# A change to a kernel

A Trainium2 kernel in Tile for eight cores. Each change is traced through the code before it is run; then its result is given, and at the end why.

## The inputs

From the reference program:

~~~python
kernel_name = 'mk_prb_d1_jaxref_r8_197b30'
_drawn_inputs = setup_float32
def setup_float32(seed: int=0):
    np.random.seed(seed)
    _w = jnp.asarray
    def _L0_attn_setup():
        import jax, jax.numpy as jnp
        import numpy as np
        import math
        HIDDEN = 128
        HEADS = 16
        HEAD_DIM = HIDDEN // HEADS
        key = jax.random.key(0)
        ks = jax.random.split(key, 7)
        B, S = (2, 256)
        scale = 1.0 / math.sqrt(HIDDEN)
        return {'x': jax.random.normal(ks[0], (B, S, HIDDEN), dtype=jnp.float32), 'Wq': jax.random.normal(ks[1], (HIDDEN, HIDDEN), dtype=jnp.float32) * scale, 'Wk': jax.random.normal(ks[2], (HIDDEN, HIDDEN), dtype=jnp.float32) * scale, 'Wv': jax.random.normal(ks[3], (HIDDEN, HIDDEN), dtype=jnp.float32) * scale, 'Wo': jax.random.normal(ks[4], (HIDDEN, HIDDEN), dtype=jnp.float32) * scale, 'quantum_phase': jax.random.normal(ks[5], (HEADS, HEAD_DIM), dtype=jnp.float32), 'quantum_amplitude': jnp.ones((HEADS, HEAD_DIM), dtype=jnp.float32)}
    _L0_attn_in = _L0_attn_setup()
    def _L0_ffn_setup():
        import jax, jax.numpy as jnp
        import numpy as np
        TOP_K = 2
        key = jax.random.key(0)
        k1, k2, k3, k4 = jax.random.split(key, 4)
        B, S, H, F, E = (2, 256, 128, 352, 8)
        hidden_states = jax.random.normal(k1, (B, S, H), dtype=jnp.float32)
        wqkv = jax.random.normal(k2, (3 * E, H), dtype=jnp.float32) * 0.02
        w1 = jax.random.normal(k3, (E, 2 * F, H), dtype=jnp.float32) * 0.02
        w2 = jax.random.normal(k4, (E, H, F), dtype=jnp.float32) * 0.02
        return {'hidden_states': hidden_states, 'wqkv': wqkv, 'w1': w1, 'w2': w2}
    _L0_ffn_in = _L0_ffn_setup()
    _d = {'L0_attn_x': _L0_attn_in['x'], 'L0_attn_Wq': _L0_attn_in['Wq'], 'L0_attn_Wk': _L0_attn_in['Wk'], 'L0_attn_Wv': _L0_attn_in['Wv'], 'L0_attn_Wo': _L0_attn_in['Wo'], 'L0_attn_quantum_phase': _L0_attn_in['quantum_phase'], 'L0_attn_quantum_amplitude': _L0_attn_in['quantum_amplitude'], 'L0_ffn_wqkv': _L0_ffn_in['wqkv'], 'L0_ffn_w1': _L0_ffn_in['w1'], 'L0_ffn_w2': _L0_ffn_in['w2']}
    _x0 = _d['L0_attn_x']
    _d['L0_attn_x'] = jax.random.normal(jax.random.fold_in(jax.random.key(0), 1), (1, 2048, 128), dtype=_x0.dtype)
    del _x0
    return _d
def setup_float32(seed=0):
    import zlib
    import numpy as np
    out = dict(_drawn_inputs(seed))
    spreads = {'L0_attn_quantum_amplitude': (1.0, 0.6)}
    factors = {'L0_attn_Wq': 3.564,
     'L0_attn_Wk': 3.18,
     'L0_attn_quantum_phase': 3.175,
     'L0_ffn_wqkv': 8.0,
     'L0_ffn_w1': 8.0,
     'L0_ffn_w2': 8.0}
    for name, (base, spread) in spreads.items():
        noise = np.random.default_rng([zlib.crc32(name.encode()), seed]).standard_normal(out[name].shape)
        drawn = base * np.exp(spread * noise) if base else spread * noise
        out[name] = jnp.asarray(drawn.astype(out[name].dtype))
    for name, factor in factors.items():
        out[name] = (out[name] * factor).astype(out[name].dtype)
    return out
def setup_inputs():
    return {k: jnp.asarray(v).astype(jnp.bfloat16) for k, v in setup_float32(0).items()}
~~~

## The kernel

This version passes the check below.

~~~python
import contextlib
import math
import numpy as np
import ml_dtypes
import concourse.bass as bass
import concourse.tile as tile
from concourse import mybir
F32 = mybir.dt.float32
F16 = mybir.dt.float16
BF = mybir.dt.bfloat16
I32 = mybir.dt.int32
OP = mybir.AluOpType
AF = mybir.ActivationFunctionType
AX = mybir.AxisListType
CORES = ("core_a", "core_b", "hbm")
ALL = [list(range(8))]
S = 2048
T = 16
OFF = 64.0
MS = 64.0
def input_shard_spec():
    return {
        "L0_attn_Wq": (None, CORES),
        "L0_attn_Wk": (None, CORES),
        "L0_attn_Wv": (None, CORES),
        "L0_attn_quantum_phase": (CORES, None),
        "L0_attn_quantum_amplitude": (CORES, None),
        "L0_ffn_w1": (CORES, None, None),
        "L0_ffn_w2": (CORES, None, None),
    }
NB, NP = 8, 8
def bc(ap, axis, n):
    a = ap.unsqueeze(axis)
    shape = list(a.shape)
    shape[axis] = n
    return a.to_broadcast(shape)
def kernel(tc: tile.TileContext, ins: dict, outs: list) -> None:
    nc = tc.nc
    x = ins["L0_attn_x"]
    out = outs[0]
    w1, w2, wqkv = ins["L0_ffn_w1"], ins["L0_ffn_w2"], ins["L0_ffn_wqkv"]
    Wo = ins["L0_attn_Wo"]
    tok = (np.arange(128)[:, None] * T + np.arange(T)[None, :]).astype(np.float64)
    ang = 2 * np.pi * tok / S
    sel_np = np.zeros((128, 18))
    for g in range(4):
        for d in range(9):
            sel_np[32 * g + d, 9 * (g % 2) + d] = 1.0
    tri_np = np.broadcast_to(np.tril(np.ones((8, 8)), -1).reshape(1, 64), (128, 64))
    c32_np = np.concatenate([np.cos(ang), np.sin(ang), np.eye(128), sel_np, tri_np], 1).astype(np.float32)
    sh = np.zeros((128, 128))
    sh[(np.arange(128) + 1) % 128, np.arange(128)] = 1.0
    c16_np = np.concatenate([
        np.eye(128).astype(ml_dtypes.bfloat16).view(np.uint16),
        (np.eye(128) - 1.0 / 128).astype(ml_dtypes.bfloat16).view(np.uint16),
        np.eye(128).astype(np.float16).view(np.uint16),
        sh.astype(np.float16).view(np.uint16)], 1).view(ml_dtypes.bfloat16)
    d32 = nc.inline_tensor(c32_np, name="c_f32")
    d16 = nc.inline_tensor(c16_np, name="c_b16")
    ET = mybir.EngineType
    with contextlib.ExitStack() as es:
        P = es.enter_context(tc.sbuf_pool(name="main", bufs=1))
        WK = es.enter_context(tc.sbuf_pool(name="work", bufs=2))
        PS = es.enter_context(tc.psum_pool(name="psS", bufs=2))
        PA = es.enter_context(tc.psum_pool(name="psA", bufs=1))
        PM = es.enter_context(tc.psum_pool(name="psM", bufs=3))
        es.enter_context(tc.manual_schedule(engines={ET.PE, ET.Activation, ET.DVE, ET.SP}))
        def misc(shape, dt):
            return PM.tile(shape, dt, name="m", tag="m")
        xs = P.tile([128, T + 2, 128], BF, name="xs")
        xv = x.rearrange("o (p t) h -> (o p) t h", t=T)
        ph = P.tile([128, 16], BF, name="ph")
        am = P.tile([128, 16], BF, name="am")
        c16 = P.tile([128, 512], BF, name="c16")
        c32 = P.tile([128, 242], F32, name="c32")
        wn = P.tile([128, 3, 16], BF, name="wn")
        nc.scalar.dma_start(out=ph[:], in_=ins["L0_attn_quantum_phase"].rearrange("h d -> (h d)").partition_broadcast(128))
        nc.scalar.dma_start(out=c16[:], in_=d16[:])
        nc.scalar.dma_start(out=am[:], in_=ins["L0_attn_quantum_amplitude"].rearrange("h d -> (h d)").partition_broadcast(128))
        for q in range(4):
            nc.sync.dma_start(out=xs[:, 4 * q:4 * q + 4, :], in_=xv[:, 4 * q:4 * q + 4, :])
        for i, n in enumerate(("q", "k", "v")):
            nc.gpsimd.dma_start(out=wn[:, i, :], in_=ins["L0_attn_W" + n][:, :])
        pid = nc.sync.partition_id()
        nc.sync.dma_start(out=xs[:, T:T + 2, :], in_=xv[:, bass.ds(pid * 2, 2), :])
        xo = xs[:, T:T + 2, :]
        nc.sync.dma_start(out=c32[:], in_=d32[:])
        w1n = P.tile([88, 8, 128], BF, name="w1n")
        w2n = P.tile([128, 352], BF, name="w2n")
        nc.sync.dma_start(out=w1n[:], in_=w1[0, :, :].rearrange("(c p) h -> p c h", p=88))
        nc.sync.dma_start(out=w2n[:], in_=w2[0, :, :])
        wr = P.tile([24, 128], BF, name="wr")
        nc.sync.dma_start(out=wr[:], in_=wqkv[:, :])
        wo = P.tile([128, 128], BF, name="wo")
        nc.sync.dma_start(out=wo[:], in_=Wo[:, :])
        idb, cmat, idh, shm = c16[:, 0:128], c16[:, 128:256], c16[:, 256:384].bitcast(F16), c16[:, 384:512].bitcast(F16)
        cs = c32[:, 0:32].rearrange("p (a t) -> p a t", a=2)
        idf, sel, tri = c32[:, 32:160], c32[:, 160:178], c32[:, 178:242].rearrange("p (a b) -> p a b", a=8)
        KN = P.tile([128, T, 2, 32], F16, name="KN")
        QN = P.tile([128, T, 2, 2, 32], F16, name="QN")
        V = P.tile([128, T, 2, 32], F16, name="V")
        KS = P.tile([128, 2, 32], F16, name="KS")
        WS = P.tile([128, 1088], BF, name="WS")
        U32 = mybir.dt.uint32
        flat = lambda t: t[:].rearrange("p t h d -> p (t h d)").bitcast(U32)
        nc.vector.memset(flat(KN), 0)
        nc.vector.memset(QN[:].rearrange("p t r h d -> p (t r h d)").bitcast(U32), 0)
        nc.vector.memset(KS[:].rearrange("p h d -> p (h d)").bitcast(U32), 0)
        nc.vector.memset(KN[:, :, :, 0:1], MS)
        nc.gpsimd.memset(flat(V), 0)
        nc.gpsimd.memset(V[:, :, :, 8:9], 1.0)
        nc.gpsimd.memset(WS[96:128, 960:1088], 0.0)
        nc.scalar.preload_act_table(AF.Sin)
        mo = P.tile([128, 4, 16], F32, name="mo")
        RND = 1.5 * 2.0 ** 23
        nc.vector.tensor_scalar(mo[:, 0, :], ph[:], 1.0 / (2 * math.pi), 0.25, OP.mult, OP.add)
        nc.vector.tensor_scalar(mo[:, 1, :], mo[:, 0, :], RND, -RND, OP.add, OP.add)
        nc.vector.tensor_tensor(mo[:, 2, :], mo[:, 0, :], mo[:, 1, :], OP.subtract)
        nc.scalar.activation(mo[:, 3, :], mo[:, 2, :], AF.Sin, scale=6.283185)
        xT = P.tile([128, T, 128], BF, name="xT")
        st = P.tile([128, T + 2, 6], F32, name="st")
        def xq(q, eng):
            pt = misc([128, 4, 128], BF)
            for t in range(4):
                nc.tensor.transpose(pt[:, t, :], xs[:, 4 * q + t, :], idb)
            eng(xT[:, 4 * q:4 * q + 4, :], pt[:])
        def stats(t0, t1):
            for t in range(t0, t1):
                nc.vector.bn_stats(st[:, t, :], xs[:, t, :])
        nc.scalar.preload_act_table(AF.Sqrt)
        xq(0, nc.scalar.copy)
        stats(0, 4)
        xq(1, nc.scalar.copy)
        stats(4, 8)
        mod2 = P.tile([128, 2, 16], F32, name="mod2")
        nc.vector.scalar_tensor_tensor(mod2[:, 0, :], mo[:, 3, :], 8.0 ** -0.25, am[:], OP.mult, OP.mult)
        nc.vector.scalar_tensor_tensor(mod2[:, 1, :], mo[:, 3, :], 2.0 ** -0.5, am[:], OP.mult, OP.mult)
        xq(2, nc.scalar.copy)
        psw = misc([128, 3, 16], F32)
        nc.tensor.matmul(psw[:].rearrange("p a b -> p (a b)"), lhsT=cmat, rhs=wn[:].rearrange("p a b -> p (a b)"), start=True, stop=True)
        wc = P.tile([128, 48], F16, name="wc")
        nc.vector.tensor_tensor(wc[:, 0:32].rearrange("p (a b) -> p a b", a=2), psw[:, 0:2, :], bc(mod2[:, 0, :], 1, 2), OP.mult)
        nc.vector.tensor_tensor(wc[:, 32:48], psw[:, 2, :], mod2[:, 1, :], OP.mult)
        xq(3, nc.scalar.copy)
        stats(8, 18)
        wt = PS.tile([128, 2, 1024], BF, name="wt", tag="s")
        pj = PS.tile([128, T, 64], F32, name="pj", tag="s")
        for t in range(T):
            nc.tensor.matmul(pj[:, t, 0:48], lhsT=xT[:, t, :], rhs=wc[:], start=True, stop=True)
        kq = P.tile([128, T, 16], F32, name="kq")
        nc.scalar.activation(kq[:], pj[:, :, 16:32], AF.Square)
        T2 = T + 2
        va = P.tile([128, 5, T2], F32, name="va")
        nc.vector.tensor_tensor(va[:, 0, :], st[:, :, 1], st[:, :, 4], OP.subtract)
        nc.vector.tensor_tensor(va[:, 1, :], st[:, :, 2], st[:, :, 5], OP.add)
        nc.vector.scalar_tensor_tensor(va[:, 2, :], va[:, 0, :], 0.25, va[:, 0, :], OP.mult, OP.mult)
        nc.vector.tensor_scalar(va[:, 1, :], va[:, 1, :], 1.0 / 128, 1e-5, OP.mult, OP.add)
        nc.vector.tensor_tensor(va[:, 3, :], va[:, 1, :], va[:, 2, :], OP.add)
        nc.vector.reciprocal(va[:, 4, :], va[:, 3, :])
        rs = P.tile([128, T2], F32, name="rs")
        nc.scalar.activation(rs[:], va[:, 4, :], AF.Sqrt)
        nc.scalar.preload_act_table(AF.Exp)
        n2 = P.tile([128, T, 2], F32, name="n2")
        nm = P.tile([128, 2], F32, name="nm")
        oh = P.tile([128, T, 2], F32, name="oh")
        nc.vector.tensor_reduce(n2[:], kq[:].rearrange("p t (h d) -> p t h d", h=2), AX.X, OP.add)
        nc.vector.tensor_tensor(n2[:], n2[:], bc(va[:, 4, 0:T], 2, 2), OP.mult)
        nc.vector.tensor_reduce(nm[:], n2[:].rearrange("p t h -> p h t"), AX.X, OP.max)
        nc.vector.tensor_tensor(oh[:], n2[:], bc(nm[:], 1, T), OP.is_equal)
        ab = P.tile([128, 2, T], F32, name="ab")
        nc.vector.tensor_tensor(ab[:], cs, bc(rs[:, 0:T], 1, 2), OP.mult)
        def rot(dst, c0, t0, n):
            for a in range(2):
                nc.vector.tensor_tensor(dst[:, t0:t0 + n, :, 1 + 8 * a:9 + 8 * a],
                                        pj[:, t0:t0 + n, c0:c0 + 16].rearrange("p t (h d) -> p t h d", h=2),
                                        bc(bc(ab[:, a, t0:t0 + n], 2, 2), 3, 8), OP.mult)
        def qrot(t0, n):
            rot(QN[:, :, 0], 0, t0, n)
            nc.vector.tensor_copy(QN[:, t0:t0 + n, 1], QN[:, t0:t0 + n, 0])
        qrot(0, 2)
        rot(KN, 16, 0, T)
        kp = P.tile([128, T, 2, 16], F16, name="kp")
        nc.vector.tensor_tensor(kp[:], KN[:, :, :, 1:17], bc(oh[:], 3, 16), OP.mult)
        with nc.allow_low_precision(reason="one-hot sum"):
            nc.vector.tensor_reduce(KS[:, :, 1:17], kp[:].rearrange("p t h d -> p h d t"), AX.X, OP.add)
        def qxpose(dst, t0, eng):
            pt = misc([128, 2, 128], F16)
            for t in range(2):
                nc.tensor.transpose(pt[:, t, :], QN[:, t0 + t].rearrange("p r h d -> p (r h d)"), idh)
            eng(dst, pt[:])
        QT1 = {}
        def qt1(b):
            QT1[b] = WK.tile([128, 2, 128], F16, name="qt1", tag="qt1")
            qxpose(QT1[b][:], 2 * b, nc.scalar.copy if b == 0 else nc.vector.tensor_copy)
        qt1(0)
        for c in range(8):
            nc.tensor.transpose(wt[:, 0, 88 * c:88 * c + 88], w1n[:, c, :], idb[0:88, 0:88])
        for c in range(3):
            n = 96 if c == 2 else 128
            nc.tensor.transpose(wt[0:n, 1, 128 * c:128 * c + 128], w2n[:, 128 * c:128 * c + n], idb)
        WA = P.tile([128, 8, 1088], BF, name="WA")
        def share(dst, src, pat="R p f -> S p R f"):
            with tc.collective(replica_groups=ALL, shared_outs=[dst], sems=1) as cc:
                (recv,) = cc.sems
                inc = cc.remote_dma_broadcast_einops(dst, src, remote_sem=recv, repeat=pat)
                cc.wait_inc(recv, inc, acquire=[dst])
        KT = P.tile([128, 8, 128], F16, name="KT")
        for i in range(2):
            pt = misc([128, 4, 128], F16)
            for j in range(4):
                jp = 4 * i + j
                nc.tensor.transpose(pt[:, j, :], KN[:, 2 * jp:2 * jp + 2, :, :].rearrange("p t h d -> p (t h d)"), idh)
            nc.scalar.copy(KT[:, 4 * i:4 * i + 4, :], pt[:])
        nc.scalar.copy(WS[:, 0:704], wt[:, 0, 0:704])
        nc.scalar.copy(WS[:, 704:960], wt[:, 1, 0:256])
        nc.scalar.copy(WS[0:96, 960:1088], wt[0:96, 1, 256:384])
        share(WA[:], WS[:])
        KST = P.tile([128, 2, 128], F16, name="KST")
        nc.gpsimd.memset(KST[:].rearrange("p h c -> p (h c)").bitcast(U32), 0)
        pt = misc([128, 128], F16)
        nc.tensor.transpose(pt[0:64, :], KS[:].rearrange("p h d -> p (h d)"), idh)
        for h in range(2):
            nc.vector.tensor_copy(KST[32 * h:32 * h + 32, h, :], pt[32 * h:32 * h + 32, :])
        q2s = {}
        def submax(b):
            ps = misc([128, 2, 2, 128], F32)
            for t in range(2):
                nc.tensor.matmul(ps[:, t].rearrange("p h c -> p (h c)"), lhsT=QT1[b][:, t, :], rhs=KST[:].rearrange("p h c -> p (h c)"), start=True, stop=True)
            sm = WK.tile([128, 2, 2], F32, name="sm", tag="sm")
            nc.vector.tensor_reduce(sm[:], ps[:], AX.X, OP.max)
            nc.vector.tensor_scalar(QN[:, 2 * b:2 * b + 2, :, :, 0], bc(sm[:], 2, 2), OFF, -1.0 / MS, OP.add, OP.mult)
        def q2make(b):
            q2s[b] = WK.tile([128, 2, 128], F16, name="qt2", tag="qt2")
            qxpose(q2s[b][:], 2 * b, nc.vector.tensor_copy)
        submax(0)
        qrot(2, 14)
        q2make(0)
        vr = P.tile([128, T + 1, 16], F16, name="vr")
        nc.vector.tensor_tensor(vr[:, 0:T, :], pj[:, :, 32:48], bc(rs[:, 0:T], 2, 16), OP.mult)
        def vmake():
            psv = misc([128, 16], F32)
            nc.tensor.matmul(psv[:], lhsT=shm, rhs=vr[:, 0, :], start=True, stop=True)
            nc.vector.tensor_copy(vr[:, T, :], psv[:])
            for h in range(2):
                nc.vector.tensor_tensor(V[:, :, h, 0:8], vr[:, 0:T, 8 * h:8 * h + 8], vr[:, 1:T + 1, 8 * h:8 * h + 8], OP.add)
        xno = P.tile([128, 2, 128], F32, name="xno")
        mo2 = P.tile([128, 2], F32, name="mo2")
        xT32 = P.tile([128, 2, 128], F32, name="xT32")
        xTb = P.tile([128, 256], BF, name="xTb")
        wrT = P.tile([128, 24], F32, name="wrT")
        mx = P.tile([128, 2, 24], F32, name="mx")
        pe = P.tile([128, 2, 8, 8], F32, name="pe")
        pm = P.tile([128, 2, 8], F32, name="pm")
        den = P.tile([128, 2, 8], F32, name="den")
        lg = P.tile([128, 2, 8], F32, name="lg")
        rk = P.tile([128, 2, 8, 8], F32, name="rk")
        rq = P.tile([128, 2, 8, 8], F32, name="rq")
        mk = P.tile([128, 2, 8], F32, name="mk")
        top = P.tile([128, 2], F32, name="top")
        cden = P.tile([128, 2], F32, name="cden")
        cw = P.tile([128, 2, 8], F32, name="cw")
        def own_xn():
            nc.vector.tensor_tensor(mo2[:], st[:, T:T2, 1], st[:, T:T2, 4], OP.add)
            nc.vector.tensor_scalar(mo2[:], mo2[:], 0.5, None, OP.mult)
            for t in range(2):
                nc.vector.tensor_scalar(xno[:, t, :], xo[:, t, :], mo2[:, t:t + 1], rs[:, T + t:T + t + 1], OP.subtract, OP.mult)
        def own_xT():
            pt = misc([128, 2, 128], F32)
            for t in range(2):
                nc.tensor.transpose(pt[:, t, :], xno[:, t, :], idf)
            nc.vector.tensor_copy(xT32[:], pt[:])
            nc.vector.tensor_copy(xTb[:], xT32[:].rearrange("p t c -> p (t c)"))
            pt = misc([128, 24], BF)
            nc.tensor.transpose(pt[:], wr[:], idb[0:24, 0:24])
            nc.vector.tensor_copy(wrT[:], pt[:])
        def router1():
            pr = misc([128, 2, 24], F32)
            for t in range(2):
                nc.tensor.matmul(pr[:, t, :], lhsT=xT32[:, t, :], rhs=wrT[:], start=True, stop=True)
            nc.vector.tensor_copy(mx[:], pr[:])
            nc.vector.tensor_tensor(pe[:], bc(mx[:, :, 0:8], 3, 8), bc(mx[:, :, 8:16], 2, 8), OP.mult)
            nc.vector.tensor_reduce(pm[:], pe[:], AX.X, OP.max)
            nc.vector.tensor_tensor(pe[:], pe[:], bc(pm[:], 3, 8), OP.subtract)
        def router2():
            nc.scalar.activation(pe[:], pe[:], AF.Exp)
        def router3():
            nc.vector.tensor_reduce(den[:], pe[:], AX.X, OP.add)
            nc.vector.reciprocal(den[:], den[:])
            nc.vector.tensor_tensor(pe[:], pe[:], bc(den[:], 3, 8), OP.mult)
            nc.vector.tensor_tensor(pe[:], pe[:], bc(mx[:, :, 16:24], 2, 8), OP.mult)
            nc.vector.tensor_reduce(lg[:], pe[:], AX.X, OP.add)
            nc.vector.tensor_tensor(rk[:], bc(lg[:], 2, 8), bc(lg[:], 3, 8), OP.is_equal)
            nc.vector.tensor_tensor(rk[:], rk[:], bc(tri, 1, 2), OP.mult)
            nc.vector.tensor_tensor(rq[:], bc(lg[:], 2, 8), bc(lg[:], 3, 8), OP.is_gt)
            nc.vector.tensor_tensor(rk[:], rk[:], rq[:], OP.add)
            nc.vector.tensor_reduce(mk[:], rk[:], AX.X, OP.add)
            nc.vector.tensor_scalar(mk[:], mk[:], 2.0, None, OP.is_lt)
            nc.vector.tensor_reduce(top[:], lg[:], AX.X, OP.max)
            nc.vector.tensor_tensor(lg[:], lg[:], bc(top[:], 2, 8), OP.subtract)
        def router4():
            nc.scalar.activation(lg[:], lg[:], AF.Exp)
        def router5():
            nc.vector.tensor_tensor(lg[:], lg[:], mk[:], OP.mult)
            nc.vector.tensor_reduce(cden[:], lg[:], AX.X, OP.add)
            nc.vector.reciprocal(cden[:], cden[:])
            nc.vector.scalar_tensor_tensor(cw[:], lg[:], 0.5, bc(cden[:], 2, 8), OP.mult, OP.mult)
        base = P.tile([128, T, 128], BF, name="base")
        evy = P.tile([128, 8, 2, 128], BF, name="evy")
        ysend = P.tile([128, 2, 128], BF, name="ysend")
        yacc = P.tile([128, 2, 128], F32, name="yacc")
        F = {}
        def h1(dst, e, off, n):
            nc.tensor.matmul(dst, lhsT=WA[:, e, off:off + n], rhs=xTb[:], start=True, stop=True)
        def f_pe1a(e):
            pa = misc([128, 2, 256], F32)
            for c in range(2):
                h1(pa[:, c, :], e, 128 * c, 128)
            F[e] = dict(pa=pa)
        def f_pe1b(e):
            p2 = misc([128, 2, 256], F32)
            h1(p2[0:96, 0, :], e, 256, 96)
            h1(p2[0:96, 1, :], e, 608, 96)
            F[e]["p2"] = p2
        def f_act1(e):
            f = F[e]
            f["th"] = WK.tile([128, 3, 256], F32, name="th", tag="th")
            nc.scalar.activation(f["th"][:, 0:2, :], f["pa"][:], AF.Tanh, scale=0.5)
        def f_act2(e):
            f = F[e]
            nc.scalar.activation(f["th"][0:96, 2, :], f["p2"][0:96, 0, :], AF.Tanh, scale=0.5)
        def f_dve1a(e):
            f = F[e]
            f["u"] = WK.tile([128, 3, 256], F32, name="u", tag="u")
            f["he"] = WK.tile([128, 3, 256], BF, name="he", tag="he")
            nc.vector.scalar_tensor_tensor(f["u"][:, 0:2, :], f["th"][:, 0:2, :], 1.0, f["pa"][:], OP.add, OP.mult)
        def f_dve1b(e):
            f = F[e]
            u, th, p2 = f["u"], f["th"], f["p2"]
            nc.vector.scalar_tensor_tensor(u[0:96, 2, :], th[0:96, 2, :], 1.0, p2[0:96, 0, :], OP.add, OP.mult)
            nc.vector.tensor_tensor(f["he"][0:96, 2, :], u[0:96, 2, :], p2[0:96, 1, :], OP.mult)
        def f_pe2(e):
            pg = misc([128, 2, 256], F32)
            for c in range(2):
                h1(pg[:, c, :], e, 352 + 128 * c, 128)
            F[e]["pg"] = pg
        def f_dve2(e):
            f = F[e]
            nc.vector.tensor_tensor(f["he"][:, 0:2, :], f["u"][:, 0:2, :], f["pg"][:], OP.mult)
        def f_pe3(e):
            he = F[e]["he"]
            py = misc([128, 2, 128], F32)
            for t in range(2):
                for c in range(3):
                    n = 96 if c == 2 else 128
                    nc.tensor.matmul(py[:, t, :], lhsT=he[0:n, c, 128 * t:128 * t + 128], rhs=WA[0:n, e, 704 + 128 * c:832 + 128 * c], start=(c == 0), stop=(c == 2))
            F[e]["py"] = py
        def f_dve3(e):
            py = F[e]["py"]
            for t in range(2):
                if e == 0:
                    nc.vector.tensor_scalar(yacc[:, t, :], py[:, t, :], cw[:, t, e:e + 1], None, OP.mult)
                else:
                    dst = ysend if e == 7 else yacc
                    nc.vector.scalar_tensor_tensor(dst[:, t, :], py[:, t, :], cw[:, t, e:e + 1], yacc[:, t, :], OP.mult, OP.add)
        def ffn_share():
            share(evy[:].rearrange("p r t c -> p r (t c)"), ysend[:].rearrange("p t c -> p (t c)"))
            nc.gpsimd.tensor_tensor(base[:], evy[:].rearrange("p r t c -> p (r t) c"), xs[:, 0:T, :], OP.add)
        NS = NB * NP
        pts, o = {}, {}
        acc = PA.tile([128, 2, 256], F32, name="acc")
        def scores(i):
            b, k, par = i // NP, i % NP // 2, i % 2
            sc = PS.tile([128, 2, 2, 256], F32, name="sc", tag="s")
            for jj in range(2):
                for h in range(2):
                    g = 2 * par + h
                    nc.tensor.matmul(sc[:, h, jj, :], lhsT=KT[32 * g:32 * g + 32, 2 * k + jj, :], rhs=q2s[b][32 * g:32 * g + 32].rearrange("p t c -> p (t c)"), start=True, stop=True)
            return sc
        def expo(i, sc):
            pt = WK.tile([128, 2, 2, 256], BF, name="pt", tag="pt", bufs=6)
            nc.scalar.activation(pt[:], sc[:], AF.Exp)
            pts[i] = pt
        def pv2(i):
            b, k = i // NP, i % NP // 2
            for jj in range(2):
                for par in range(2):
                    for h in range(2):
                        g = 2 * par + h
                        nc.tensor.matmul(acc[32 * g:32 * g + 32, b % 2, :], lhsT=V[:, 2 * (2 * k + jj) + par, h, :], rhs=pts[i + par][:, h, jj, :], start=(k + jj == 0), stop=(k == NP // 2 - 1 and jj == 1))
        def fin1(b):
            oT = WK.tile([128, 256], F32, name="oT", tag="oT")
            nc.vector.tensor_copy(oT[:], acc[:, b % 2, :])
            o[b] = [oT]
        def fin2(b):
            oT = o[b][0]
            nat = misc([128, 2, 2, 9], F32)
            for t in range(2):
                nc.tensor.matmul(nat[:, t].rearrange("p h d -> p (h d)"), lhsT=oT[:, 128 * t:128 * t + 128], rhs=sel, start=True, stop=True)
            rl = WK.tile([128, 2, 2], F32, name="rl", tag="rl")
            nc.vector.reciprocal(rl[:], nat[:, :, :, 8])
            on = WK.tile([128, 2, 2, 8], F16, name="on", tag="on")
            nc.vector.tensor_tensor(on[:], nat[:, :, :, 0:8], bc(rl[:], 3, 8), OP.mult)
            o[b].append(on)
        def fin3(b):
            on = o[b][1]
            po = misc([16, 2, 128], F16)
            for t in range(2):
                nc.tensor.transpose(po[:, t, :], on[:, t].rearrange("p h d -> p (h d)"), idh)
            osend = WK.tile([16, 256], F16, name="osend", tag="osend")
            nc.vector.tensor_copy(osend[:], po[:].rearrange("p t c -> p (t c)"))
            ev = P.tile([128, 256], F16, name=f"ev{b}")
            share(ev[:], osend[:], "R p f -> S (R p) f")
            o[b].append(ev)
        def fin4(b):
            ev = o[b][2]
            pf = misc([128, 2, 128], F32)
            for t in range(2):
                nc.tensor.matmul(pf[:, t, :], lhsT=ev[:, 128 * t:128 * t + 128], rhs=wo[:], start=True, stop=True)
            ot = WK.tile([128, 2, 128], BF, name="ot", tag="ot")
            nc.vector.tensor_tensor(ot[:], pf[:], base[:, 2 * b:2 * b + 2, :], OP.add)
            nc.sync.dma_start(out=out.rearrange("o (p t) h -> (o p) t h", t=T)[:, 2 * b:2 * b + 2, :], in_=ot[:])
        C = {i: [] for i in range(NS + 8)}
        A = {i: [] for i in range(NS + 8)}
        M = {i: [] for i in range(NS + 8)}
        def at(d, i, f, *a):
            d[i].append((f, a))
        for b in range(1, NB):
            i = NP * (b - 1)
            at(M, i + 1, qt1, b)
            at(M, i + 3, submax, b)
            at(M, i + 5, q2make, b)
        at(A, 0, vmake)
        at(A, 1, own_xn)
        at(M, 3, own_xT)
        at(M, 5, router1)
        at(A, 7, router2)
        at(A, 7, router3)
        at(A, 9, router4)
        at(A, 9, router5)
        seq = [(f_pe1a, 0), (f_pe1b, 0), (f_pe2, 0)]
        for e in range(1, 8):
            seq += [(f_pe1a, e), (f_pe3, e - 1), (f_pe1b, e), (f_pe2, e)]
        seq += [None, (f_pe3, 7)]
        P0, NPR = 6, 18
        for k, it in enumerate(seq):
            if it is None:
                continue
            f, e = it
            i = 2 * (P0 + k * NPR // len(seq)) + 1
            at(M, i, f, e)
            for g in {f_pe1a: [f_act1, f_dve1a], f_pe1b: [f_act2, f_dve1b], f_pe2: [f_dve2], f_pe3: [f_dve3]}[f]:
                at(A, i + 1, g, e)
        yl = 2 * (P0 + (len(seq) - 1) * NPR // len(seq)) + 2
        at(A, yl, ffn_share)
        for b in range(NB - 1):
            at(M, NP * b + 9, fin1, b)
            at(M, NP * b + 11, fin2, b)
            at(M, NP * b + 13, fin3, b)
        for b in range(6):
            at(M, yl + 11 + 2 * b, fin4, b)
        def run(d, i):
            for f, a in d.get(i, []):
                f(*a)
        for i in range(NS):
            sc = scores(i)
            run(C, i)
            expo(i, sc)
            run(A, i)
            if i % 2:
                if i >= 3:
                    pv2(i - 3)
                run(M, i)
        pv2(NS - 2)
        fin1(7)
        fin2(7)
        fin3(7)
        for i in range(NS, NS + 8):
            run(A, i)
            run(M, i)
        fin4(6)
        fin4(7)
~~~

## The check

Each version is built for the chip and then run in the instruction-level simulator with its race detector on. The run must end, and the outputs must be finite and agree with the reference within bounds. A version can fail by a data race, a semaphore race, a deadlock, NaN or inf, wrong values, a read of memory that it has not written, or a refusal by the build. The simulator fills memory that was never written with NaN and refuses most reads of bytes that still belong to an earlier tile. Tile gives a tile its slot at its first write; tiles of one tag take their slots in the order in which the code first writes them, while other ready work may be reordered; a deadlock over slots is found when the kernel is built.

## Change 1, to the kernel above

~~~diff
--- before.py
+++ after.py
@@ -57,33 +57,35 @@
         sh.astype(np.float16).view(np.uint16)], 1).view(ml_dtypes.bfloat16)
     d32 = nc.inline_tensor(c32_np, name="c_f32")
     d16 = nc.inline_tensor(c16_np, name="c_b16")
+    dsel = nc.inline_tensor(np.eye(T, dtype=np.float32), name="c_own")
     ET = mybir.EngineType
     with contextlib.ExitStack() as es:
         P = es.enter_context(tc.sbuf_pool(name="main", bufs=1))
         WK = es.enter_context(tc.sbuf_pool(name="work", bufs=2))
         PS = es.enter_context(tc.psum_pool(name="psS", bufs=2))
         PA = es.enter_context(tc.psum_pool(name="psA", bufs=1))
-        PM = es.enter_context(tc.psum_pool(name="psM", bufs=3))
+        PM = es.enter_context(tc.psum_pool(name="psM", bufs=1))
+        PF = es.enter_context(tc.psum_pool(name="psF", bufs=2))
         es.enter_context(tc.manual_schedule(engines={ET.PE, ET.Activation, ET.DVE, ET.SP}))
         def misc(shape, dt):
             return PM.tile(shape, dt, name="m", tag="m")
-        xs = P.tile([128, T + 2, 128], BF, name="xs")
+        def fbank(shape, dt):
+            return PF.tile(shape, dt, name="f", tag="f")
+        xs = P.tile([128, T, 128], BF, name="xs")
         xv = x.rearrange("o (p t) h -> (o p) t h", t=T)
         ph = P.tile([128, 16], BF, name="ph")
         am = P.tile([128, 16], BF, name="am")
         c16 = P.tile([128, 512], BF, name="c16")
         c32 = P.tile([128, 242], F32, name="c32")
         wn = P.tile([128, 3, 16], BF, name="wn")
+        nc.scalar.dma_start(out=c16[:], in_=d16[:])
         nc.scalar.dma_start(out=ph[:], in_=ins["L0_attn_quantum_phase"].rearrange("h d -> (h d)").partition_broadcast(128))
-        nc.scalar.dma_start(out=c16[:], in_=d16[:])
-        nc.scalar.dma_start(out=am[:], in_=ins["L0_attn_quantum_amplitude"].rearrange("h d -> (h d)").partition_broadcast(128))
+        nc.scalar.preload_act_table(AF.Sin)
         for q in range(4):
             nc.sync.dma_start(out=xs[:, 4 * q:4 * q + 4, :], in_=xv[:, 4 * q:4 * q + 4, :])
         for i, n in enumerate(("q", "k", "v")):
             nc.gpsimd.dma_start(out=wn[:, i, :], in_=ins["L0_attn_W" + n][:, :])
-        pid = nc.sync.partition_id()
-        nc.sync.dma_start(out=xs[:, T:T + 2, :], in_=xv[:, bass.ds(pid * 2, 2), :])
-        xo = xs[:, T:T + 2, :]
+        nc.scalar.dma_start(out=am[:], in_=ins["L0_attn_quantum_amplitude"].rearrange("h d -> (h d)").partition_broadcast(128))
         nc.sync.dma_start(out=c32[:], in_=d32[:])
         w1n = P.tile([88, 8, 128], BF, name="w1n")
         w2n = P.tile([128, 352], BF, name="w2n")
@@ -93,6 +95,11 @@
         nc.sync.dma_start(out=wr[:], in_=wqkv[:, :])
         wo = P.tile([128, 128], BF, name="wo")
         nc.sync.dma_start(out=wo[:], in_=Wo[:, :])
+        pid = nc.sync.partition_id()
+        xo = P.tile([128, 2, 128], BF, name="xo")
+        nc.sync.dma_start(out=xo[:], in_=xv[:, bass.ds(pid * 2, 2), :])
+        own = P.tile([128, 2, T], F32, name="own")
+        nc.sync.dma_start(out=own[:], in_=dsel[bass.ds(pid * 2, 2), :].partition_broadcast(128))
         idb, cmat, idh, shm = c16[:, 0:128], c16[:, 128:256], c16[:, 256:384].bitcast(F16), c16[:, 384:512].bitcast(F16)
         cs = c32[:, 0:32].rearrange("p (a t) -> p a t", a=2)
         idf, sel, tri = c32[:, 32:160], c32[:, 160:178], c32[:, 178:242].rearrange("p (a b) -> p a b", a=8)
@@ -110,7 +117,6 @@
         nc.gpsimd.memset(flat(V), 0)
         nc.gpsimd.memset(V[:, :, :, 8:9], 1.0)
         nc.gpsimd.memset(WS[96:128, 960:1088], 0.0)
-        nc.scalar.preload_act_table(AF.Sin)
         mo = P.tile([128, 4, 16], F32, name="mo")
         RND = 1.5 * 2.0 ** 23
         nc.vector.tensor_scalar(mo[:, 0, :], ph[:], 1.0 / (2 * math.pi), 0.25, OP.mult, OP.add)
@@ -118,71 +124,80 @@
         nc.vector.tensor_tensor(mo[:, 2, :], mo[:, 0, :], mo[:, 1, :], OP.subtract)
         nc.scalar.activation(mo[:, 3, :], mo[:, 2, :], AF.Sin, scale=6.283185)
         xT = P.tile([128, T, 128], BF, name="xT")
-        st = P.tile([128, T + 2, 6], F32, name="st")
-        def xq(q, eng):
-            pt = misc([128, 4, 128], BF)
+        st = P.tile([128, T, 6], F32, name="st")
+        def xq(q):
+            pt = fbank([128, 4, 128], BF)
             for t in range(4):
                 nc.tensor.transpose(pt[:, t, :], xs[:, 4 * q + t, :], idb)
-            eng(xT[:, 4 * q:4 * q + 4, :], pt[:])
+            nc.scalar.copy(xT[:, 4 * q:4 * q + 4, :], pt[:])
         def stats(t0, t1):
             for t in range(t0, t1):
                 nc.vector.bn_stats(st[:, t, :], xs[:, t, :])
-        nc.scalar.preload_act_table(AF.Sqrt)
-        xq(0, nc.scalar.copy)
+        xq(0)
+        xq(1)
         stats(0, 4)
-        xq(1, nc.scalar.copy)
-        stats(4, 8)
         mod2 = P.tile([128, 2, 16], F32, name="mod2")
-        nc.vector.scalar_tensor_tensor(mod2[:, 0, :], mo[:, 3, :], 8.0 ** -0.25, am[:], OP.mult, OP.mult)
-        nc.vector.scalar_tensor_tensor(mod2[:, 1, :], mo[:, 3, :], 2.0 ** -0.5, am[:], OP.mult, OP.mult)
-        xq(2, nc.scalar.copy)
+        nc.gpsimd.tensor_tensor(mod2[:, 0, :], mo[:, 3, :], am[:], OP.mult)
+        nc.gpsimd.tensor_scalar(mod2[:, 1, :], mod2[:, 0, :], 2.0 ** -0.5, None, OP.mult)
+        nc.gpsimd.tensor_scalar(mod2[:, 0, :], mod2[:, 0, :], 8.0 ** -0.25, None, OP.mult)
+        stats(4, 10)
+        xq(2)
         psw = misc([128, 3, 16], F32)
         nc.tensor.matmul(psw[:].rearrange("p a b -> p (a b)"), lhsT=cmat, rhs=wn[:].rearrange("p a b -> p (a b)"), start=True, stop=True)
         wc = P.tile([128, 48], F16, name="wc")
         nc.vector.tensor_tensor(wc[:, 0:32].rearrange("p (a b) -> p a b", a=2), psw[:, 0:2, :], bc(mod2[:, 0, :], 1, 2), OP.mult)
         nc.vector.tensor_tensor(wc[:, 32:48], psw[:, 2, :], mod2[:, 1, :], OP.mult)
-        xq(3, nc.scalar.copy)
-        stats(8, 18)
+        xq(3)
+        stats(10, 16)
+        nc.scalar.preload_act_table(AF.Sqrt)
         wt = PS.tile([128, 2, 1024], BF, name="wt", tag="s")
         pj = PS.tile([128, T, 64], F32, name="pj", tag="s")
         for t in range(T):
             nc.tensor.matmul(pj[:, t, 0:48], lhsT=xT[:, t, :], rhs=wc[:], start=True, stop=True)
         kq = P.tile([128, T, 16], F32, name="kq")
         nc.scalar.activation(kq[:], pj[:, :, 16:32], AF.Square)
-        T2 = T + 2
-        va = P.tile([128, 5, T2], F32, name="va")
+        for c in range(8):
+            nc.tensor.transpose(wt[:, 0, 88 * c:88 * c + 88], w1n[:, c, :], idb[0:88, 0:88])
+        for c in range(3):
+            n = 96 if c == 2 else 128
+            nc.tensor.transpose(wt[0:n, 1, 128 * c:128 * c + 128], w2n[:, 128 * c:128 * c + n], idb)
+        va = P.tile([128, 5, T], F32, name="va")
         nc.vector.tensor_tensor(va[:, 0, :], st[:, :, 1], st[:, :, 4], OP.subtract)
         nc.vector.tensor_tensor(va[:, 1, :], st[:, :, 2], st[:, :, 5], OP.add)
         nc.vector.scalar_tensor_tensor(va[:, 2, :], va[:, 0, :], 0.25, va[:, 0, :], OP.mult, OP.mult)
         nc.vector.tensor_scalar(va[:, 1, :], va[:, 1, :], 1.0 / 128, 1e-5, OP.mult, OP.add)
         nc.vector.tensor_tensor(va[:, 3, :], va[:, 1, :], va[:, 2, :], OP.add)
         nc.vector.reciprocal(va[:, 4, :], va[:, 3, :])
-        rs = P.tile([128, T2], F32, name="rs")
+        rs = P.tile([128, T], F32, name="rs")
         nc.scalar.activation(rs[:], va[:, 4, :], AF.Sqrt)
         nc.scalar.preload_act_table(AF.Exp)
         n2 = P.tile([128, T, 2], F32, name="n2")
         nm = P.tile([128, 2], F32, name="nm")
         oh = P.tile([128, T, 2], F32, name="oh")
         nc.vector.tensor_reduce(n2[:], kq[:].rearrange("p t (h d) -> p t h d", h=2), AX.X, OP.add)
-        nc.vector.tensor_tensor(n2[:], n2[:], bc(va[:, 4, 0:T], 2, 2), OP.mult)
+        nc.vector.tensor_tensor(n2[:], n2[:], bc(va[:, 4, :], 2, 2), OP.mult)
         nc.vector.tensor_reduce(nm[:], n2[:].rearrange("p t h -> p h t"), AX.X, OP.max)
         nc.vector.tensor_tensor(oh[:], n2[:], bc(nm[:], 1, T), OP.is_equal)
         ab = P.tile([128, 2, T], F32, name="ab")
-        nc.vector.tensor_tensor(ab[:], cs, bc(rs[:, 0:T], 1, 2), OP.mult)
+        nc.vector.tensor_tensor(ab[:], cs, bc(rs[:], 1, 2), OP.mult)
         def rot(dst, c0, t0, n):
             for a in range(2):
                 nc.vector.tensor_tensor(dst[:, t0:t0 + n, :, 1 + 8 * a:9 + 8 * a],
                                         pj[:, t0:t0 + n, c0:c0 + 16].rearrange("p t (h d) -> p t h d", h=2),
                                         bc(bc(ab[:, a, t0:t0 + n], 2, 2), 3, 8), OP.mult)
-        def qrot(t0, n):
-            rot(QN[:, :, 0], 0, t0, n)
+        rot(QN[:, :, 0], 0, 0, 2)
+        ks = P.tile([128, T, 2, 8], F32, name="ks")
+        kr = P.tile([128, 2, 8], F32, name="kr")
+        oa = P.tile([128, 2, 2, T], F32, name="oa")
+        ar = P.tile([128, 2, 2], F32, name="ar")
+        cn = P.tile([128, 2], F32, name="cn")
+        nc.vector.tensor_tensor(ks[:], pj[:, :, 16:32].rearrange("p t (h d) -> p t h d", h=2), bc(oh[:], 3, 8), OP.mult)
+        nc.vector.tensor_tensor(oa[:], bc(ab[:], 1, 2), bc(oh[:].rearrange("p t h -> p h t"), 2, 2), OP.mult)
+        nc.vector.tensor_reduce(kr[:], ks[:].rearrange("p t h d -> p h d t"), AX.X, OP.add)
+        nc.vector.tensor_reduce(ar[:], oa[:], AX.X, OP.add)
+        nc.vector.tensor_tensor(KS[:, :, 1:17].rearrange("p h (a d) -> p h a d", a=2), bc(kr[:], 2, 2), bc(ar[:], 3, 8), OP.mult)
+        def qrep(t0, n):
             nc.vector.tensor_copy(QN[:, t0:t0 + n, 1], QN[:, t0:t0 + n, 0])
-        qrot(0, 2)
-        rot(KN, 16, 0, T)
-        kp = P.tile([128, T, 2, 16], F16, name="kp")
-        nc.vector.tensor_tensor(kp[:], KN[:, :, :, 1:17], bc(oh[:], 3, 16), OP.mult)
-        with nc.allow_low_precision(reason="one-hot sum"):
-            nc.vector.tensor_reduce(KS[:, :, 1:17], kp[:].rearrange("p t h d -> p h d t"), AX.X, OP.add)
         def qxpose(dst, t0, eng):
             pt = misc([128, 2, 128], F16)
             for t in range(2):
@@ -193,34 +208,27 @@
             QT1[b] = WK.tile([128, 2, 128], F16, name="qt1", tag="qt1")
             qxpose(QT1[b][:], 2 * b, nc.scalar.copy if b == 0 else nc.vector.tensor_copy)
         qt1(0)
-        for c in range(8):
-            nc.tensor.transpose(wt[:, 0, 88 * c:88 * c + 88], w1n[:, c, :], idb[0:88, 0:88])
-        for c in range(3):
-            n = 96 if c == 2 else 128
-            nc.tensor.transpose(wt[0:n, 1, 128 * c:128 * c + 128], w2n[:, 128 * c:128 * c + n], idb)
         WA = P.tile([128, 8, 1088], BF, name="WA")
         def share(dst, src, pat="R p f -> S p R f"):
             with tc.collective(replica_groups=ALL, shared_outs=[dst], sems=1) as cc:
                 (recv,) = cc.sems
                 inc = cc.remote_dma_broadcast_einops(dst, src, remote_sem=recv, repeat=pat)
                 cc.wait_inc(recv, inc, acquire=[dst])
-        KT = P.tile([128, 8, 128], F16, name="KT")
-        for i in range(2):
-            pt = misc([128, 4, 128], F16)
-            for j in range(4):
-                jp = 4 * i + j
-                nc.tensor.transpose(pt[:, j, :], KN[:, 2 * jp:2 * jp + 2, :, :].rearrange("p t h d -> p (t h d)"), idh)
-            nc.scalar.copy(KT[:, 4 * i:4 * i + 4, :], pt[:])
-        nc.scalar.copy(WS[:, 0:704], wt[:, 0, 0:704])
-        nc.scalar.copy(WS[:, 704:960], wt[:, 1, 0:256])
-        nc.scalar.copy(WS[0:96, 960:1088], wt[0:96, 1, 256:384])
-        share(WA[:], WS[:])
         KST = P.tile([128, 2, 128], F16, name="KST")
         nc.gpsimd.memset(KST[:].rearrange("p h c -> p (h c)").bitcast(U32), 0)
         pt = misc([128, 128], F16)
         nc.tensor.transpose(pt[0:64, :], KS[:].rearrange("p h d -> p (h d)"), idh)
         for h in range(2):
             nc.vector.tensor_copy(KST[32 * h:32 * h + 32, h, :], pt[32 * h:32 * h + 32, :])
+        rot(KN, 16, 0, T)
+        nc.scalar.copy(WS[:, 0:704], wt[:, 0, 0:704])
+        KT = P.tile([128, 8, 128], F16, name="KT")
+        def ktmake(i):
+            pt = fbank([128, 4, 128], F16)
+            for j in range(4):
+                jp = 4 * i + j
+                nc.tensor.transpose(pt[:, j, :], KN[:, 2 * jp:2 * jp + 2, :, :].rearrange("p t h d -> p (t h d)"), idh)
+            nc.scalar.copy(KT[:, 4 * i:4 * i + 4, :], pt[:])
         q2s = {}
         def submax(b):
             ps = misc([128, 2, 2, 128], F32)
@@ -233,10 +241,17 @@
             q2s[b] = WK.tile([128, 2, 128], F16, name="qt2", tag="qt2")
             qxpose(q2s[b][:], 2 * b, nc.vector.tensor_copy)
         submax(0)
-        qrot(2, 14)
+        ktmake(0)
+        ktmake(1)
+        nc.scalar.copy(WS[:, 704:960], wt[:, 1, 0:256])
+        nc.scalar.copy(WS[0:96, 960:1088], wt[0:96, 1, 256:384])
+        share(WA[:], WS[:])
+        qrep(0, 2)
         q2make(0)
+        rot(QN[:, :, 0], 0, 2, 14)
+        qrep(2, 14)
         vr = P.tile([128, T + 1, 16], F16, name="vr")
-        nc.vector.tensor_tensor(vr[:, 0:T, :], pj[:, :, 32:48], bc(rs[:, 0:T], 2, 16), OP.mult)
+        nc.vector.tensor_tensor(vr[:, 0:T, :], pj[:, :, 32:48], bc(rs[:], 2, 16), OP.mult)
         def vmake():
             psv = misc([128, 16], F32)
             nc.tensor.matmul(psv[:], lhsT=shm, rhs=vr[:, 0, :], start=True, stop=True)
@@ -259,11 +274,17 @@
         top = P.tile([128, 2], F32, name="top")
         cden = P.tile([128, 2], F32, name="cden")
         cw = P.tile([128, 2, 8], F32, name="cw")
+        sw = P.tile([128, 2, 2, T], F32, name="sw")
+        ro = P.tile([128, 2, 2], F32, name="ro")
         def own_xn():
-            nc.vector.tensor_tensor(mo2[:], st[:, T:T2, 1], st[:, T:T2, 4], OP.add)
-            nc.vector.tensor_scalar(mo2[:], mo2[:], 0.5, None, OP.mult)
-            for t in range(2):
-                nc.vector.tensor_scalar(xno[:, t, :], xo[:, t, :], mo2[:, t:t + 1], rs[:, T + t:T + t + 1], OP.subtract, OP.mult)
+            nc.vector.tensor_tensor(sw[:, 0], own[:], bc(st[:, :, 1], 1, 2), OP.mult)
+            nc.vector.tensor_tensor(sw[:, 1], own[:], bc(st[:, :, 4], 1, 2), OP.mult)
+            nc.vector.tensor_tensor(sw[:, 0], sw[:, 0], sw[:, 1], OP.add)
+            nc.vector.tensor_tensor(sw[:, 1], own[:], bc(rs[:], 1, 2), OP.mult)
+            nc.vector.tensor_reduce(ro[:], sw[:], AX.X, OP.add)
+            nc.vector.tensor_scalar(mo2[:], ro[:, 0, :], 0.5, None, OP.mult)
+            for t in range(2):
+                nc.vector.tensor_scalar(xno[:, t, :], xo[:, t, :], mo2[:, t:t + 1], ro[:, 1, t:t + 1], OP.subtract, OP.mult)
         def own_xT():
             pt = misc([128, 2, 128], F32)
             for t in range(2):
@@ -304,7 +325,6 @@
             nc.vector.tensor_reduce(cden[:], lg[:], AX.X, OP.add)
             nc.vector.reciprocal(cden[:], cden[:])
             nc.vector.scalar_tensor_tensor(cw[:], lg[:], 0.5, bc(cden[:], 2, 8), OP.mult, OP.mult)
-        base = P.tile([128, T, 128], BF, name="base")
         evy = P.tile([128, 8, 2, 128], BF, name="evy")
         ysend = P.tile([128, 2, 128], BF, name="ysend")
         yacc = P.tile([128, 2, 128], F32, name="yacc")
@@ -312,12 +332,12 @@
         def h1(dst, e, off, n):
             nc.tensor.matmul(dst, lhsT=WA[:, e, off:off + n], rhs=xTb[:], start=True, stop=True)
         def f_pe1a(e):
-            pa = misc([128, 2, 256], F32)
+            pa = fbank([128, 2, 256], F32)
             for c in range(2):
                 h1(pa[:, c, :], e, 128 * c, 128)
             F[e] = dict(pa=pa)
         def f_pe1b(e):
-            p2 = misc([128, 2, 256], F32)
+            p2 = fbank([128, 2, 256], F32)
             h1(p2[0:96, 0, :], e, 256, 96)
             h1(p2[0:96, 1, :], e, 608, 96)
             F[e]["p2"] = p2
@@ -339,7 +359,7 @@
             nc.vector.scalar_tensor_tensor(u[0:96, 2, :], th[0:96, 2, :], 1.0, p2[0:96, 0, :], OP.add, OP.mult)
             nc.vector.tensor_tensor(f["he"][0:96, 2, :], u[0:96, 2, :], p2[0:96, 1, :], OP.mult)
         def f_pe2(e):
-            pg = misc([128, 2, 256], F32)
+            pg = fbank([128, 2, 256], F32)
             for c in range(2):
                 h1(pg[:, c, :], e, 352 + 128 * c, 128)
             F[e]["pg"] = pg
@@ -357,14 +377,11 @@
         def f_dve3(e):
             py = F[e]["py"]
             for t in range(2):
-                if e == 0:
-                    nc.vector.tensor_scalar(yacc[:, t, :], py[:, t, :], cw[:, t, e:e + 1], None, OP.mult)
-                else:
-                    dst = ysend if e == 7 else yacc
-                    nc.vector.scalar_tensor_tensor(dst[:, t, :], py[:, t, :], cw[:, t, e:e + 1], yacc[:, t, :], OP.mult, OP.add)
+                dst = ysend if e == 7 else yacc
+                src = xo if e == 0 else yacc
+                nc.vector.scalar_tensor_tensor(dst[:, t, :], py[:, t, :], cw[:, t, e:e + 1], src[:, t, :], OP.mult, OP.add)
         def ffn_share():
             share(evy[:].rearrange("p r t c -> p r (t c)"), ysend[:].rearrange("p t c -> p (t c)"))
-            nc.gpsimd.tensor_tensor(base[:], evy[:].rearrange("p r t c -> p (r t) c"), xs[:, 0:T, :], OP.add)
         NS = NB * NP
         pts, o = {}, {}
         acc = PA.tile([128, 2, 256], F32, name="acc")
@@ -397,7 +414,10 @@
             for t in range(2):
                 nc.tensor.matmul(nat[:, t].rearrange("p h d -> p (h d)"), lhsT=oT[:, 128 * t:128 * t + 128], rhs=sel, start=True, stop=True)
             rl = WK.tile([128, 2, 2], F32, name="rl", tag="rl")
+            lz = WK.tile([128, 2, 2], F32, name="lz", tag="lz")
             nc.vector.reciprocal(rl[:], nat[:, :, :, 8])
+            nc.vector.tensor_scalar(lz[:], nat[:, :, :, 8], 0.0, 2.0 ** -28, OP.mult, OP.add)
+            nc.vector.scalar_tensor_tensor(rl[:], rl[:], 2.0 ** 28, lz[:], OP.mult, OP.mult)
             on = WK.tile([128, 2, 2, 8], F16, name="on", tag="on")
             nc.vector.tensor_tensor(on[:], nat[:, :, :, 0:8], bc(rl[:], 3, 8), OP.mult)
             o[b].append(on)
@@ -417,7 +437,7 @@
             for t in range(2):
                 nc.tensor.matmul(pf[:, t, :], lhsT=ev[:, 128 * t:128 * t + 128], rhs=wo[:], start=True, stop=True)
             ot = WK.tile([128, 2, 128], BF, name="ot", tag="ot")
-            nc.vector.tensor_tensor(ot[:], pf[:], base[:, 2 * b:2 * b + 2, :], OP.add)
+            nc.vector.tensor_tensor(ot[:], pf[:], evy[:, b], OP.add)
             nc.sync.dma_start(out=out.rearrange("o (p t) h -> (o p) t h", t=T)[:, 2 * b:2 * b + 2, :], in_=ot[:])
         C = {i: [] for i in range(NS + 8)}
         A = {i: [] for i in range(NS + 8)}
@@ -437,27 +457,26 @@
         at(A, 7, router3)
         at(A, 9, router4)
         at(A, 9, router5)
-        seq = [(f_pe1a, 0), (f_pe1b, 0), (f_pe2, 0)]
-        for e in range(1, 8):
-            seq += [(f_pe1a, e), (f_pe3, e - 1), (f_pe1b, e), (f_pe2, e)]
-        seq += [None, (f_pe3, 7)]
-        P0, NPR = 6, 18
-        for k, it in enumerate(seq):
-            if it is None:
-                continue
-            f, e = it
-            i = 2 * (P0 + k * NPR // len(seq)) + 1
-            at(M, i, f, e)
-            for g in {f_pe1a: [f_act1, f_dve1a], f_pe1b: [f_act2, f_dve1b], f_pe2: [f_dve2], f_pe3: [f_dve3]}[f]:
-                at(A, i + 1, g, e)
-        yl = 2 * (P0 + (len(seq) - 1) * NPR // len(seq)) + 2
-        at(A, yl, ffn_share)
+        P0 = 5
+        for e in range(8):
+            i = 2 * (P0 + 3 * e) + 1
+            at(M, i, f_pe1a, e)
+            at(A, i + 1, f_act1, e)
+            at(A, i + 2, f_dve1a, e)
+            at(M, i + 2, f_pe1b, e)
+            at(A, i + 3, f_act2, e)
+            at(A, i + 4, f_dve1b, e)
+            at(M, i + 4, f_pe2, e)
+            at(A, i + 5, f_dve2, e)
+            at(M, i + (8 if e < 7 else 6), f_pe3, e)
+            at(A, i + (9 if e < 7 else 7), f_dve3, e)
+        at(A, 2 * (P0 + 21) + 8, ffn_share)
         for b in range(NB - 1):
-            at(M, NP * b + 9, fin1, b)
+            M[NP * b + 9].insert(0, (fin1, (b,)))
             at(M, NP * b + 11, fin2, b)
             at(M, NP * b + 13, fin3, b)
         for b in range(6):
-            at(M, yl + 11 + 2 * b, fin4, b)
+            at(M, NS, fin4, b)
         def run(d, i):
             for f, a in d.get(i, []):
                 f(*a)
~~~

### Trace

1. Hunks in order.
   - New inline `dsel`. PM goes from bufs=3 to 1, with a new PF pool (bufs=2, tag "f") and helper `fbank`.
   - `xs` loses its two own rows. `xo` and `own` become separate tiles loaded by sync DMAs with `pid`.
   - The Sin preload moves up, and `xq` uses `fbank`. `mod2` moves to gpsimd.
   - The weight transposes into `wt` move to before the `va` arithmetic. `va`, `rs` and `st` shrink to T.
   - `KS` is now built from `ks`, `kr`, `oa`, `ar`. `rot(KN)`, `ktmake`, the WS copies and `qrep` are reordered.
   - `own_xn` selects by one-hot `own`. `base` is gone, and `f_dve3` seeds from `xo` and `ot` adds `evy[:, b]`.
   - `f_pe1a`, `f_pe1b` and `f_pe2` use `fbank`. `f_pe3` is not in the diff and keeps `py = misc(...)`.
   - `fin2` gets `lz`. The FFN schedule is now i = 2*(5+3e)+1, `fin1` goes first in its M list, and `fin4` for b<6 goes to step 64.

2. PSUM space. `sc` is 2*2*256*4 = 4096 B, two banks, times 2 slots = 4. `acc` is 2048 B = 1, PM is 1, PF is 2. The total is 8 of the 8 banks the Trainium skill's PSUM page gives. A `misc` tile of [128,2,2,128] F32 is 2048 B, and pa, p2 and pg are 2048 B each, so each fits one bank.

3. Own rows and selection. `own` is [128,2,16], from two rows of the identity. `bc(st[:, :, 1], 1, 2)` is [128,2,16], matching `sw[:, 0]`. The sum over t picks the own token's statistics, and `ro[:, 1, t]` its rs. Each tile is written before its read, so shapes and producers agree.

4. Is the new `KS` right? `kr[h,d]` sums K at the one-hot token and `ar[h,a]` sums its cos or sin factor. The product at (h,a,d) equals the rotated key at that token. Column 0 stays at the zero of the KS memset. Closed apart from exact ties.

5. Does `qt1(0)` read unset QN for r=1? QN is memset to 0, and KST rows 64–127 are zero by the gpsimd memset, so the product is finite. Later `submax(0)` writes column 0 for both r, then `qrep(0, 2)` copies r=0 to r=1 ahead of `q2make(0)`. Closed by that order on DVE.

6. gpsimd `mod2` reads `mo` and `am`, both SBUF, and no PSUM. `lz` and `rl` each read `nat` as a single PSUM input. Legal.

7. Residual. `yacc` at e=0 is py*cw + xo, and `ysend` at e=7 carries the sum. Rank b's two tokens land in `evy[:, b]`, the tokens 2b and 2b+1 that `fin4(b)` needs. This matches `pid * 2`.

8. PF slots, e=0: pa is written in M 11, read by `f_act1` in A 12 and `f_dve1a` in A 13. p2 is written in M 13 and finally read by `f_dve1b` in A 15. pg is written in M 15 into pa's slot, already released in A 13, and is read in A 16. The next pa comes in M 17 and takes p2's slot, released in A 15. In the setup, each `xq` and `ktmake` tile is copied out before the next one. The rhythm repeats every 6 steps without a blocked slot.

9. PM with a single slot. Setup order: psw is read by the two wc products; the qt1 tile is copied; the KS transpose is copied to KST; submax is reduced; q2make is copied. Each reader stands before the next `misc` write. In the loop qt1, submax, q2make, own_xT, router1, fin2, fin3 and fin4 also write and read inside one call. The only tile left open across calls is `py`: `f_pe3` writes it in M and `f_dve3` reads it in the following A.

10. Which `misc` tiles fall between them? For e<7 `f_pe3` sits at 11+6e+8 = 19, 25, 31, 37, 43, 49, 55, and for e=7 at 59. `f_dve3` is one step later, in A. `fin2(b)` sits at 8b+11 = 11, 19, 27, 35, 43, 51, 59, and `fin3(b)` at 13, 21, 29, 37, 45, 53, 61. They coincide at 19, 37, 43 and 59.

11. Order inside M 19. The `at` calls run submax first (b=3: 16+3 = 19), then the FFN loop appends `f_pe3(0)`, then the last loop appends `fin2(1)`. Only `fin1` got `insert(0, ...)`. So M 19 is submax(3), f_pe3(0), fin2(1).

12. Machine trace at step 19. submax(3) takes the slot, and its reduce on DVE frees it. `f_pe3(0)` writes `py` into the slot. `fin2(1)` then needs `nat = misc(...)`, whose first write is the PE matmul with `rhs=sel`. It must wait until `py` is released. The only reader of `py` is `f_dve3(0)` in A 20. On DVE the code issues `reciprocal(rl[:], nat[:, :, :, 8])` before that `f_dve3(0)`.

13. Could DVE run `f_dve3(0)` ahead of the reciprocal? The kernel enters `manual_schedule(engines={ET.PE, ET.Activation, ET.DVE, ET.SP})`; its implementation is not printed, but by its name and engine set PE and DVE keep code order. The Trainium skill's PSUM page also calls the VectorE queue strict FIFO. Then the nat matmul waits for `f_dve3(0)`, which stands behind the reciprocal, which waits for the nat matmul: a cycle. With PM bufs=3 before the change, nat would have had another slot.

14. Does another order on PE escape it? Tiles of tag "m" take slots in code order, py before nat, so nat cannot go first. The scores of step 20 stand after nat on PE and cannot release `py` either. The same cycle recurs at 37 with fin3(3), at 43 with fin2(4) and at 59 with fin2(6).

15. Forecast: numerics, bank count, operand rules and the PF rotation hold. The single "m" slot held by `py` across `fin2(1)` at step 19 makes a slot cycle between PE and DVE on every schedule that keeps code order. It should be found when the kernel is built, before any value is computed. The remaining doubt is whether the manual schedule really fixes the DVE order.

Verdict before the run: it deadlocks (chance of passing: 5 in 100).

### Result

The version deadlocked.

~~~text
concourse.bass_interp.DeadlockException: Deadlock detected!
Tile m_713 (needed by I-714, InstMatmult from kernel.py::415) is waiting for a slot of tag 'm' (without tag= or offset=, a tile's tag is its name) of pool 'psM' (bufs=1); all of that tag's slots are held by m_703.
If the tiles on a line above must be live at the same time, raise bufs= for their tag or give some of them another tag.
Core 0, ins I-715, InstMatmult from kernel.py::415 deadlocked waiting for instruction I-714, InstMatmult from kernel.py::415 to start in instruction I-715
Core 0, ins I-718, InstReciprocal from kernel.py::418 deadlocked waiting for instruction I-715, InstMatmult from kernel.py::415 to complete in instruction I-718
Core 0, ins I-718, InstReciprocal from kernel.py::418 deadlocked waiting for instruction I-714, InstMatmult from kernel.py::415 to complete in instruction I-718
Core 0, ins I-719, InstTensorScalarPtr from kernel.py::419 deadlocked waiting for instruction I-715, InstMatmult from kernel.py::415 to complete in instruction I-719
Core 0, ins I-719, InstTensorScalarPtr from kernel.py::419 deadlocked waiting for instruction I-714, InstMatmult from kernel.py::415 to complete in instruction I-719
Core 0, ins I-719, InstTensorScalarPtr from kernel.py::419 deadlocked waiting for instruction I-718, InstReciprocal from kernel.py::418 to start in instruction I-719
Core 0, ins I-720, InstTensorScalarPtr from kernel.py::420 deadlocked waiting for instruction I-718, InstReciprocal from kernel.py::418 to complete in instruction I-720
Core 0, ins I-720, InstTensorScalarPtr from kernel.py::420 deadlocked waiting for instruction I-719, InstTensorScalarPtr from kernel.py::419 to complete in instruction I-720
Core 0, ins I-722, InstTensorTensor from kernel.py::422 deadlocked waiting for instruction I-720, InstTensorScalarPtr from kernel.py::420 to complete in instruction I-722
Core 0, ins I-722, InstTensorTensor from kernel.py::422 deadl
~~~

## Trying a fix

Step 12 found this fault: m_703 is likely its `py`, m_713 the `nat` needed by I-714, with psM's bufs=1, and I-718 the reciprocal waiting on I-714 and I-715. A repair must put fin2 and fin3 ahead of `f_pe3` in every shared M list; all eight banks are taken.

~~~diff
--- before.py
+++ after.py
@@ -474,6 +474,6 @@
         for b in range(NB - 1):
             M[NP * b + 9].insert(0, (fin1, (b,)))
-            at(M, NP * b + 11, fin2, b)
-            at(M, NP * b + 13, fin3, b)
+            M[NP * b + 11].insert(0, (fin2, (b,)))
+            M[NP * b + 13].insert(0, (fin3, (b,)))
         for b in range(6):
             at(M, NS, fin4, b)
~~~

At 19, 37, 43 and 59 `f_pe3` becomes last in M, and `f_dve3` follows in the next A with no misc tile between. fin2 still follows fin1 by two steps and fin3 follows fin2. PSUM stays at 8 banks, and the PF rotation is unchanged. The remaining risk is a value, race or DMA fault elsewhere in the large change, such as the dynamic `dsel` load or the new `lz` scaling, which the deadlock may have hidden. Chance of passing: 86 in 100.

The patched version passed the check.

The patched version passed, not run on a chip: the deadlock is gone and no second fault shows. The numbers in the message fit `py` as the holder: if tiles and instructions share one count, 703 is `py`, 704 to 709 are the six matmuls of `f_pe3`, 710 to 712 are `p2` and its two matmuls, and 713 is `nat`. Moving fin2 and fin3 cures the fault; all of the change stays, only code order at shared steps shifts. Not "A repair must": `py = fbank(...)` is another place, untested. Not "`f_pe3` becomes last in M": at 19, 37 and 43 `f_pe1b` follows it, with a tile of tag "f".

## Why change 1 failed

The deciding rule comes from the message and the check's text: a tile takes a slot of its tag at its first write and waits while all slots are held. In the original kernel PM had `bufs=3`, so one open `py` did not occupy every slot.

On a chip. The build stops while the instructions are being ordered, so no program exists and nothing reaches a chip.

The trace in hindsight. Step 11 is false in its list: it leaves out `f_pe1b(1)`, which M 19 holds between `f_pe3(0)` and `fin2(1)`; its tile is of tag "f", so the cycle stands. Steps 9, 10, 12 and 13 decided it, with the order of `f_pe3(0)` before `fin2(1)` from step 11. The recounted meetings of `f_pe3` with a later `fin2` or `fin3` are 19, 37, 43 and 59, as stated; the failing version stopped before it could show those after 19, and the patched version passes them with the order turned round. Step 13 guessed from the name `manual_schedule` that DVE keeps code order; the deadlock fits that guess, since `f_dve3(0)` did not run ahead of the reciprocal and release `py`. Step 9 leaves `vmake` out of its list, but that tile too is written and read within one call.

To carry over. When a pool tag is cut to one slot, list every tile of that tag whose write and last read sit in different scheduled calls. Then order the callbacks of each step, append order included, and look for another tile of the tag first written between the two. Such a tile only waits, unless the last read of the open tile stands, on its engine or through other waits, behind something that needs the new tile; then the slots form a cycle.
